# A change to a kernel

A Trainium2 kernel in raw Bass. Each change is traced through the code before it is run; then its result is given, and at the end why.

## The inputs

From the reference program:

~~~python
kernel_name = 'mk_vit_tower_cls_d1_tok_img1024_r4_0a2d14'
~~~

The reference program's inputs, by name, type and shape:

~~~text
x: float32 [64, 3, 96, 96]
cls_tok: float32 [1, 1, 256]
L0_tok_W: float32 [256, 768]
L0_tok_b: float32 [256]
L0_attn_W_key: float32 [256, 256]
L0_attn_W_query: float32 [256, 256]
L0_attn_W_value: float32 [256, 256]
L0_attn_W_proj: float32 [256, 256]
L0_ffn_weight: float32 [256, 256]
L0_ffn_bias: float32 [256]
~~~

## The kernel

This version passes the check below. Parts that the changes do not touch are left out, as marked.

~~~python
from contextlib import ExitStack
import concourse.bass as bass
from concourse import mybir
ACT = mybir.ActivationFunctionType
ALU = mybir.AluOpType
F32 = mybir.dt.float32
F32R = mybir.dt.float32r
BF16 = mybir.dt.bfloat16
F16 = mybir.dt.float16
I32 = mybir.dt.int32
AX_X = mybir.AxisListType.X
IMAGES, CHANNELS, SIDE, PATCH = 64, 3, 96, 16
DIM, HEADS = 256, 16
HEAD = DIM // HEADS
TOKENS = 1 + (SIDE // PATCH) ** 2
PER_GROUP = 3
ROWS = PER_GROUP * TOKENS
GROUPS = -(-IMAGES // PER_GROUP)
PATCH_DIM = CHANNELS * PATCH * PATCH
CHUNKS = PATCH_DIM // 128
HALVES = DIM // 128
EPS = 1e-5
FP8_MAX = 448.0
SCORE_SCALE = (DIM ** -0.5) ** 2 * HEAD ** -0.5
ONES = 1.0 / (DIM ** -0.5) ** 2
MASKED = -(2.0 ** 100)
MASK_ROW = 64
PAIRS = GROUPS // 2
# ... lines 29 to 34 stand in the diff
        def sb(name, shape, dt=F32):
            return ctx.enter_context(nc.sbuf_tensor(name, shape, dt))
        def sem(name):
            return ctx.enter_context(nc.semaphore(name))
        w_tok_sb = sb("w_tok_sb", [128, CHUNKS, DIM])
        w_tok_high = sb("w_tok_high", [128, CHUNKS, DIM], F32R)
# ... lines 41 to 46 stand in the diff
        parity_sb = sb("parity_sb", [128, 2])
        aux_keys_sb = sb("aux_keys_sb", [AUX, HEADS, ROWS])
        aux_keys_bf = sb("aux_keys_bf", [AUX, HEADS, ROWS], BF16)
        aux_queries_sb = sb("aux_queries_sb", [AUX, ROWS])
        aux_bf = sb("aux_bf", [AUX, ROWS], BF16)
        minus_half = sb("minus_half", [128, 1])
# ... lines 53 to 58 stand in the diff
        x_sb = [sb(f"x_sb{p}", [128, CHUNKS, ROWS]) for p in range(2)]
        x_high = [sb(f"x_high{p}", [128, CHUNKS, ROWS], F32R) for p in range(2)]
        x_low = [sb(f"x_low{p}", [128, CHUNKS, ROWS], F32R) for p in range(2)]
        stats = [sb(f"stats{p}", [ROWS, 6]) for p in range(2)]
        mean_var = [sb(f"mean_var{p}", [ROWS, 2]) for p in range(2)]
        var_eps = [sb(f"var_eps{p}", [ROWS, 1]) for p in range(2)]
# ... lines 65 to 70 stand in the diff
        k_low = [sb(f"k_low{p}", [128, HALVES, ROWS], F32R) for p in range(2)]
        q_full = sb("q_full", [128, HALVES, 2, ROWS])
        q_high = [sb(f"q_high{p}", [128, HALVES, 2, ROWS], F32R) for p in range(2)]
        q_low = [sb(f"q_low{p}", [128, HALVES, 2, ROWS], F32R) for p in range(2)]
        v_parts = [sb(f"v_parts{p}", [ROWS, HEADS, PARTS, VW], BF16) for p in range(2)]
        v_rest = sb("v_rest", [ROWS, HEADS, HEAD])
        row_max = sb("row_max", [ROWS, HEADS])
        probs = sb("probs", [ROWS, HEADS, ROWS])
        probs_high = sb("probs_high", [ROWS, HEADS, ROWS], F16)
        probs_low = sb("probs_low", [ROWS, HEADS, ROWS], F16)
# ... lines 81 to 87 stand in the diff
        amax_all = sb("amax_all", [128, 2])
        amax_inv = sb("amax_inv", [128, 2])
        fp8_scale = sb("fp8_scale", [128, 2])
        fp8_unscale = sb("fp8_unscale", [128, 2])
        unscale = sb("unscale", [128, 1])
        w_t = sb("w_t", [128, HALVES * DIM])
        w_magic = sb("w_magic", [128, HALVES * DIM])
        w_sum = sb("w_sum", [128, HALVES * DIM])
        w_fp8 = sb("w_fp8", [128, HALVES, DIM], BF16)
        y_scaled = [sb(f"y_scaled{p}", [ROWS, 2 * DIM]) for p in range(2)]
        y_clip = [sb(f"y_clip{p}", [ROWS, 2 * DIM]) for p in range(2)]
        y_magic = [sb(f"y_magic{p}", [ROWS, 2 * DIM]) for p in range(2)]
        y_sum = [sb(f"y_sum{p}", [ROWS, 2 * DIM]) for p in range(2)]
        y_fp8 = [sb(f"y_fp8{p}", [ROWS, 2, DIM], BF16) for p in range(2)]
        y_fp8_t = [sb(f"y_fp8_t{p}", [128, 4, 112], BF16) for p in range(2)]
        ffn = [sb(f"ffn{p}", [ROWS, 2, DIM], BF16) for p in range(2)]
        result = [sb(f"result{p}", [ROWS, 2, DIM]) for p in range(2)]
        bank = [ctx.enter_context(nc.psum_tensor(f"bank{b}", [128, 512], F32)) for b in range(4)]
        scores = [ctx.enter_context(nc.psum_tensor(f"scores{b}", [128, 2, 512], F32)) for b in range(2)]
        x_loaded = [sem(f"x_loaded{p}") for p in range(2)]
        w_tok_loaded = [sem(f"w_tok_loaded{part}") for part in range(2)]
        row_terms_loaded = sem("row_terms_loaded")
        masks_loaded = sem("masks_loaded")
        consts_loaded = sem("consts_loaded")
        qkv_weights_loaded = sem("qkv_weights_loaded")
        late_weights_loaded = sem("late_weights_loaded")
        w_ffn_loaded = sem("w_ffn_loaded")
        row_add_ready = sem("row_add_ready")
        w_high_ready, w_low_ready = sem("w_high_ready"), sem("w_low_ready")
# ... lines 117 to 122 stand in the diff
        k_high_ready = sem("k_high_ready")
        masks_ready = sem("masks_ready")
        ident_ready = sem("ident_ready")
        tok_done, h_added, stats_done, aggr_done, eps_added, rstd_ready, ln_ready = [
            sem(n) for n in ("tok_done", "h_added", "stats_done", "aggr_done", "eps_added", "rstd_ready", "ln_ready")]
        t1_done, t1_copied, q_done, k_done, v_done, q_copied, k_copied, v_copied = [
            sem(n) for n in ("t1_done", "t1_copied", "q_done", "k_done", "v_done", "q_copied", "k_copied", "v_copied")]
        scores_done, max_ready, mt_done, shift_high, shift_ready, shifted_done, exp_done = [
            sem(n) for n in ("scores_done", "max_ready", "mt_done", "shift_high", "shift_ready", "shifted_done", "exp_done")]
        pv_done, sum_inverted, attn_ready, t2_done, t2_copied, proj_done, h2_added = [
            sem(n) for n in ("pv_done", "sum_inverted", "attn_ready", "t2_done", "t2_copied", "proj_done", "h2_added")]
        stats2_done, aggr2_done, eps2_added, rstd2_ready, normed_ready, amax_ready = [
            sem(n) for n in ("stats2_done", "aggr2_done", "eps2_added", "rstd2_ready", "normed_ready", "amax_ready")]
        col_ready, col_turned, one_ready, row_ready, amax_spread = [
            sem(n) for n in ("col_ready", "col_turned", "one_ready", "row_ready", "amax_spread")]
        scale_step, w_step, w_ready, x_scale_ready = [
            sem(n) for n in ("scale_step", "w_step", "w_ready", "x_scale_ready")]
        y_scaled_done, y_clipped, y_exponent, y_magic_done, y_summed, y_rounded = [
            sem(n) for n in ("y_scaled_done", "y_clipped", "y_exponent", "y_magic_done", "y_summed", "y_rounded")]
        y_turned, y_t_copied, ffn_done, ffn_ready, result_ready = [
            sem(n) for n in ("y_turned", "y_t_copied", "ffn_done", "ffn_ready", "result_ready")]
        stored = [sem(f"stored{p}") for p in range(2)]
        def groups(n):
            return min(n, GROUPS) if isinstance(n, int) else n
        def wait(eng, semaphore, n):
            if not isinstance(n, int) or n > 0:
                eng.wait_ge(semaphore, n)
        def runs(i, lead):
            return not isinstance(i, int) or 0 <= i + lead < GROUPS
        def pass_one(eng, step, after={}):
            for i in range(-3, 3):
                step(i, i % 2)
                if i in after:
                    after[i]()
            with eng.Fori(3, GROUPS - 4, 2) as i:
                step(i, 1)
                step(i + 1, 0)
            for i in range(GROUPS - 3, GROUPS + 2):
                step(i, i % 2)
        def pass_two(eng, step):
            for u in range(3):
                step(u, u % 2, 0)
            with eng.Fori(3, 8, 2) as u:
                step(u, 1, 0)
                step(u + 1, 0, 0)
            step(9, 1, 0)
            step(10, 0, 1)
# ... lines 170 to 173 left out
        def _(sp):
# ... lines 175 to 184 left out
            sp.dma_start(w_q_sb[:, :, :], w_q).then_inc(qkv_weights_loaded, 16)
            sp.dma_start(w_k_sb[:, :, :], w_k).then_inc(qkv_weights_loaded, 16)
            sp.dma_start(w_v_sb[:, :, :], w_v).then_inc(qkv_weights_loaded, 16)
            sp.dma_start(aux_queries_sb[:, :], aux_queries).then_inc(masks_loaded, 16)
            sp.dma_start(aux_keys_sb[:, :, :], aux_keys).then_inc(masks_loaded, 16)
            sp.dma_start(ffn_bias_sb[:, :], ffn_bias).then_inc(late_weights_loaded, 16)
            sp.dma_start(w_proj_sb[:, :, :], w_proj).then_inc(late_weights_loaded, 16)
# ... lines 192 to 201 left out
                else:
                    sp.dma_start(out_rows[2 * u * ROWS:(2 * u + 1) * ROWS, :], result[p][:, 0, :]).then_inc(stored[p], 16)
                    new = IMAGES * TOKENS - (GROUPS - 1) * ROWS
                    sp.dma_start(out_rows[(GROUPS - 1) * ROWS:IMAGES * TOKENS, :],
                                 result[p][ROWS - new:ROWS, 1, :]).then_inc(stored[p], 16)
            pass_two(sp, store)
            sp.wait_ge(stored[0], 6 * 32)
            sp.wait_ge(stored[1], 5 * 32)
        @block.tensor
# ... lines 211 to 217 stand in the diff
                mm.then_inc(t1_done, 1)
            def turn_max(g):
                pe.wait_ge(max_ready, 2 * g + 2)
                wait(pe, h2_added, g - 1)
# ... lines 222 to 227 stand in the diff
                    for n, (xs, ws) in enumerate(products):
                        mm = pe.matmul(bank[2][0:ROWS, 0:DIM], xs[:, c, :], ws[:, c, :],
                                       start=(c == 0 and n == 0), stop=(c == CHUNKS - 1 and n == 2))
                mm.then_inc(tok_done, 1)
            def weighted_values(g, p):
                pe.wait_ge(v_parts_ready, g + 1)
                for b, out_bank in ((0, 3), (1, 0)):
                    pe.wait_ge(probs_low_ready, 2 * g + 1 + b)
                    if b == 0:
                        pe.wait_ge(v_copied, groups(g + 2))
                    else:
                        pe.wait_ge(t1_copied, groups(g + 3))
                    for s in range(8):
                        head = SLOT_HEAD[b * 8 + s]
                        at = (head // 8 * 4 + head % 4) * PARTS * VW
                        for part in (probs_high, probs_low):
                            mm = pe.matmul(bank[out_bank][0:ROWS, at:at + PARTS * VW], part[:, b * 8 + s, :],
                                           v_parts[p][:, head, :, :], start=(part is probs_high), stop=(part is probs_low))
                    mm.then_inc(pv_done, 1)
            def queries_and_keys(g):
                pe.wait_ge(t1_copied, g + 1)
                for w, b, done in ((w_q_sb, 1, q_done), (w_k_sb, 2, k_done)):
                    if b == 1:
                        wait(pe, shift_ready, g)
                    else:
                        wait(pe, h_added, groups(g + 2))
                    for half in range(HALVES):
                        for c in range(HALVES):
                            mm = pe.matmul(bank[b][:, half * ROWS:(half + 1) * ROWS],
                                           w[:, c, half * 128:(half + 1) * 128], ln_t[:, c, :],
# ... lines 258 to 267 stand in the diff
                for c in range(HALVES):
                    mm = pe.transpose(bank[0][:, c * 112:c * 112 + ROWS], attn[:, c * 8:(c + 1) * 8, :],
                                      ident_sb[0:ROWS, 0:ROWS])
                mm.then_inc(t2_done, 1)
            def shifted_scores(g, p):
                pe.wait_ge(shift_ready, g + 1)
                pe.wait_ge(q_low_ready, g + 1)
                products = [(k_high[p], q_high[p]), (k_high[p], q_low[p]), (k_low[p], q_high[p])]
                for b in range(2):
                    for s in range(8):
                        pe.matmul(scores[b][0:ROWS, s // 4, (s % 4) * ROWS:(s % 4 + 1) * ROWS],
                                  aux_keys_bf[:, b * 8 + s, :], aux_bf[:, :],
                                  start=(s % 4 == 0), stop=False, skip_group_check=True)
                    for half in range(HALVES):
                        for n, (ks, qs) in enumerate(products):
                            for j in range(2):
                                r = 32 * (2 * b + j)
                                mm = pe.matmul(scores[b][0:ROWS, j, half * 2 * ROWS:(half + 1) * 2 * ROWS],
                                               ks[r:r + 32, half, :], qs[r:r + 32, half, :, :],
# ... lines 287 to 297 stand in the diff
                pe.wait_ge(k_copied, g + 1)
                for b in range(2):
                    wait(pe, exp_done, 2 * g - 1 + b)
                    for j in range(2):
                        pe.matmul(scores[b][0:ROWS, j, 0:4 * ROWS], aux_bf[MASK_ROW:AUX, :],
                                  aux_keys_bf[MASK_ROW:AUX, 0:4, :], start=True, stop=False, skip_group_check=True)
                    for half in range(HALVES):
                        for j in range(2):
                            r = 32 * (2 * b + j)
                            mm = pe.matmul(scores[b][0:ROWS, j, half * 2 * ROWS:(half + 1) * 2 * ROWS],
                                           q_plain[r:r + 32, half, :], k_parity[r:r + 32, half, :, :],
# ... lines 309 to 318 stand in the diff
                    weighted_values(i - 1, 1 - p)
                if runs(i, 1):
                    queries_and_keys(i + 1)
                if runs(i, -1):
                    turn_attention(i - 1)
                if runs(i, 0):
                    shifted_scores(i, p)
                if runs(i, 1):
# ... lines 327 to 337 stand in the diff
                pe.wait_ge(y_rounded, u + 1)
                turned = bank[p][:, :].bitcast(BF16)
                for k in range(2):
                    for c in range(HALVES):
                        s = (2 * k + c) * 112
                        mm = pe.transpose(turned[:, s:s + ROWS], y_fp8[p][:, k, c * 128:(c + 1) * 128],
                                          ident_bf[0:ROWS, 0:ROWS])
                mm.then_inc(y_turned, 1)
                pe.wait_ge(y_t_copied, u + 1)
                wait(pe, ffn_ready, u - 1)
                for k in range(2):
                    for c in range(HALVES):
# ... lines 350 to 369 stand in the diff
        @block.scalar
        def _(act):
            def round_patches(g, p):
                act.wait_ge(x_loaded[p], (g // 2 + 1) * 16 if isinstance(g, int) else (g + 2 - p) * 8)
                wait(act, tok_done, g - 1)
                act.activation(x_high[p][:, :, :], x_sb[p][:, :, :], ACT.Copy).then_inc(x_high_ready, 1)
# ... lines 376 to 383 stand in the diff
                wait(act, q_low_ready, g)
                src = bank[1][:, 0:HALVES * ROWS].rearrange("p (c t) -> p c t", c=2)
                act.activation(q_plain[:, :, :], src, ACT.Copy)
                for e in range(2):
                    ins = act.activation(q_full[:, :, e, :], src, ACT.Copy, scale=parity_sb[:, e:e + 1])
                ins.then_inc(q_copied, 1)
            def round_values(g, p):
                act.wait_ge(v_done, g + 1)
                wait(act, pv_done, 2 * g - 2)
                act.activation(v_parts[p][:, :, 0, 0:HEAD], bank[3][0:ROWS, 0:DIM].rearrange("p (h d) -> p h d", h=HEADS),
                               ACT.Copy).then_inc(v_high_ready, 1)
# ... lines 395 to 401 stand in the diff
                    act.wait_ge(shifted_done, 2 * g + 1 + b)
                    wait(act, probs_low_ready, 2 * g - 1 + b)
                    wait(act, pv_done, 2 * g - 1 + b)
                    for dst in (probs, probs_high):
                        ins = act.activation(dst[:, b * 8:(b + 1) * 8, :].rearrange("p (j s) t -> p j (s t)", j=2),
                                             scores[b][0:ROWS, :, 0:4 * ROWS], ACT.Exp)
                    ins.then_inc(exp_done, 1)
            def step(i, p):
                if runs(i, 1):
# ... lines 411 to 416 stand in the diff
                    copy_attn_t(i - 1)
                if runs(i, 0):
                    exponentials(i)
                if runs(i, 1):
                    round_values(i + 1, 1 - p)
            def scale_pair(u, p):
                wait(act, y_clipped, u - 1)
                act.activation(y_scaled[p][:, :], normed[:, bass.ds(u * 2, 2), :].rearrange("p g d -> p (g d)"),
                               ACT.Copy, scale=fp8_scale[0:ROWS, 1:2]).then_inc(y_scaled_done, 1)
            def copy_turned(u, p):
                act.wait_ge(y_turned, u + 1)
                wait(act, ffn_done, u - 1)
                turned = bank[p][:, :].bitcast(BF16)[:, 0:448].rearrange("p (s t) -> p s t", s=4)
                act.activation(y_fp8_t[p][:, :, 0:ROWS], turned[:, :, 0:ROWS], ACT.Copy).then_inc(y_t_copied, 1)
            def convert_constants():
                act.wait_ge(consts_loaded, 32)
                act.activation(ident_bf[:, :], ident_sb[:, :], ACT.Copy).then_inc(ident_ready, 1)
                act.wait_ge(masks_loaded, 32)
# ... lines 435 to 440 stand in the diff
                    act.wait_ge(w_tok_loaded[part], 16)
                    act.activation(w_tok_high[:, cs, :], w_tok_sb[:, cs, :], ACT.Copy).then_inc(w_high_ready, 1)
            pass_one(act, step, {-3: round_tok_weights, -2: convert_constants})
            act.wait_ge(x_scale_ready, 1)
            for u in range(2):
                scale_pair(u, u)
            def scale_ahead(u, p, last):
                if not isinstance(u, int) or u + 2 < PAIRS:
                    scale_pair(u + 2, p)
                copy_turned(u, p)
# ... lines 451 to 456 stand in the diff
            for p in range(2):
                pool.memset(v_parts[p][:, :, :, HEAD:VW], 0.0).then_inc(v_zeroed, 1)
            pool.wait_ge(v_zeroed, 2)
            for p in range(2):
                pool.memset(v_parts[p][:, :, 0, HEAD:VW], ONES).then_inc(pool_consts, 1)
            pool.wait_ge(pool_consts, 5)
            def inverse_deviation(g, q, aggr, added, ready):
                pool.wait_ge(aggr, g + 1)
                pool.tensor_tensor(var_eps[q][:, :], mean_var[q][:, 1:2], eps_col[0:ROWS, :], ALU.add).then_inc(added, 1)
                pool.wait_ge(added, g + 1)
                pool.tensor_tensor(rstd[q][:, :], var_eps[q][:, :], minus_half[0:ROWS, :], ALU.pow).then_inc(ready, 1)
            def low_patches(g, p):
                pool.wait_ge(x_high_ready, g + 1)
# ... lines 470 to 475 stand in the diff
                pool.tensor_tensor(q_low[p][:, :, :, :], q_full[:, :, :, :], q_high[p][:, :, :, :].bitcast(F32),
                                   ALU.subtract).then_inc(q_low_ready, 1)
            def low_values(g, p):
                pool.wait_ge(v_middle_ready, g + 1)
                pool.tensor_tensor(v_parts[p][:, :, 2, 0:HEAD], v_rest[:, :, :], v_parts[p][:, :, 1, 0:HEAD],
                                   ALU.subtract).then_inc(v_parts_ready, 1)
            def low_probs(g):
                for b in range(2):
                    pool.wait_ge(exp_done, 2 * g + 1 + b)
                    wait(pool, pv_done, 2 * g - 1 + b)
                    part = slice(b * 8, (b + 1) * 8)
# ... lines 487 to 504 stand in the diff
                wait(pool, y_turned, u - 1)
                pool.tensor_tensor(y_fp8[p][:, :, :].rearrange("p g d -> p (g d)"), y_sum[p][:, :], y_magic[p][:, :],
                                   ALU.subtract).then_inc(y_rounded, 1)
            def add_residual(u, p):
                pool.wait_ge(ffn_ready, u + 1)
                wait(pool, stored[p], (u // 2) * 32 if isinstance(u, int) else (u - p) * 16)
                pool.tensor_tensor(result[p][:, :, :], ffn[p][:, :, :], h[:, bass.ds(u * 2, 2), :], ALU.add).then_inc(result_ready, 1)
            def round_and_add(u, p, last):
                round_pair(u, p)
                if not isinstance(u, int) or u > 1:
                    add_residual(u - 2, p)
            pool.wait_ge(h2_kept, GROUPS)
            pass_two(pool, round_and_add)
            for u in range(PAIRS - 2, PAIRS):
                add_residual(u, u % 2)
        @block.vector
        def _(dve):
            def split_max(g):
                dve.wait_ge(mt_done, g + 1)
                wait(dve, shifted_done, 2 * g)
                dve.tensor_copy(aux_bf[0:HEADS, :], bank[1][0:HEADS, 0:ROWS]).then_inc(shift_high, 1)
# ... lines 526 to 531 stand in the diff
                dve.tensor_tensor(tok[0][:, :], bank[2][0:ROWS, 0:DIM], row_add_sb[:, :], ALU.add).then_inc(h_added, 1)
            def token_statistics(g):
                dve.wait_ge(row_add_ready, 1)
                dve.wait_ge(h_added, g + 1)
                dve.tensor_copy(h[:, bass.ds(g, 1), :].rearrange("p g d -> p (g d)"), tok[0][:, :]).then_inc(h_kept, 1)
                dve.bn_stats(stats[0][:, :], tok[0][:, :]).then_inc(stats_done, 1)
                dve.wait_ge(row_add_ready, 1)
                dve.wait_ge(stats_done, g + 1)
                dve.bn_aggr(mean_var[0][:, :], stats[0][:, :]).then_inc(aggr_done, 1)
            def layernorm(g):
                dve.wait_ge(rstd_ready, g + 1)
                wait(dve, t1_done, g)
                dve.tensor_scalar(ln[:, :], tok[0][:, :], mean_var[0][:, 0:1], rstd[0][:, 0:1],
                                  ALU.subtract, ALU.mult).then_inc(ln_ready, 1)
            def split_keys(g, p):
                dve.wait_ge(k_done, g + 1)
                wait(dve, scores_done, 2 * g)
                wait(dve, shifted_done, 2 * g - 2)
                src = bank[2][:, 0:HALVES * ROWS].rearrange("p (c t) -> p c t", c=2)
                dve.tensor_copy(k_high[p][:, :, :], src).then_inc(k_high_ready, 1)
                for e in range(2):
                    dve.tensor_scalar(k_parity[:, :, e, :], src, parity_sb[:, e:e + 1], None, ALU.mult)
                dve.wait_ge(k_high_ready, g + 1)
                dve.tensor_tensor(k_low[p][:, :, :], src, k_high[p][:, :, :].bitcast(F32), ALU.subtract).then_inc(k_copied, 1)
# ... lines 556 to 558 left out
            def middle_values(g, p):
                dve.wait_ge(v_high_ready, g + 1)
                wait(dve, v_parts_ready, g)
                dve.tensor_tensor(v_rest[:, :, :], bank[3][0:ROWS, 0:DIM].rearrange("p (h d) -> p h d", h=HEADS),
                                  v_parts[p][:, :, 0, 0:HEAD], ALU.subtract).then_inc(v_copied, 1)
                dve.wait_ge(v_copied, g + 1)
                dve.tensor_copy(v_parts[p][:, :, 1, 0:HEAD], v_rest[:, :, :]).then_inc(v_middle_ready, 1)
            def maxima(g):
                wait(dve, mt_done, g)
# ... lines 568 to 572 left out
            def add_attention(g):
                dve.wait_ge(proj_done, g + 1)
                dve.wait_ge(h_kept, g + 1)
                wait(dve, normed_ready, g)
                hg = h[:, bass.ds(g, 1), :].rearrange("p g d -> p (g d)")
                dve.tensor_tensor(tok[1][:, :], bank[1][0:ROWS, 0:DIM], hg, ALU.add).then_inc(h2_added, 1)
# ... lines 579 to 587 left out
            def second_layernorm(g):
                dve.wait_ge(rstd2_ready, g + 1)
                ng = normed[:, bass.ds(g, 1), :].rearrange("p g d -> p (g d)")
                dve.tensor_scalar(ng, tok[1][:, :], mean_var[1][:, 0:1], rstd[1][:, 0:1], ALU.subtract, ALU.mult).then_inc(normed_ready, 1)
                dve.wait_ge(normed_ready, g + 1)
                dve.tensor_reduce(group_amax[:, bass.ds(g, 1)], ng, AX_X, ALU.max, apply_absolute_value=True).then_inc(amax_ready, 1)
            def divide_by_sum(g):
                for b, src_bank in ((0, 3), (1, 0)):
                    dve.wait_ge(pv_done, 2 * g + 1 + b)
                    dst = weighted[:, :, :].rearrange("p (f b q) d -> p f b q d", f=2, b=2)[:, :, b]
                    src = bank[src_bank][0:ROWS, 0:8 * PARTS * VW].rearrange("p (h n d) -> p h d n", h=8, n=PARTS)
                    for f in range(2):
                        ins = dve.tensor_reduce(dst[:, f], src[:, f * 4:(f + 1) * 4], AX_X, ALU.add)
# ... lines 601 to 604 left out
                wait(dve, t2_done, g)
# ... lines 606 to 608 left out
            def step(i, p):
                if runs(i, 2):
                    tokens(i + 2)
                if runs(i, 0):
                    split_max(i)
                if runs(i, -1):
                    divide_by_sum(i - 1)
                if runs(i, 2):
                    token_statistics(i + 2)
                if runs(i, -2):
                    second_statistics(i - 2)
                if runs(i, 1):
                    split_keys(i + 1, 1 - p)
                if runs(i, 2):
# ... lines 623 to 640 stand in the diff
                dve.wait_ge(scale_step, 4 * n + 1)
                dve.reciprocal(amax_inv[:, n:n + 1], amax_all[:, n:n + 1]).then_inc(scale_step, 1)
                dve.wait_ge(scale_step, 4 * n + 2)
                dve.tensor_scalar(fp8_scale[:, n:n + 1], amax_inv[:, n:n + 1], FP8_MAX, FP8_MAX, ALU.mult, ALU.min).then_inc(scale_step, 1)
                dve.wait_ge(scale_step, 4 * n + 3)
                dve.reciprocal(fp8_unscale[:, n:n + 1], fp8_scale[:, n:n + 1]).then_inc(scale_step, 1)
                dve.wait_ge(scale_step, 4 * n + 4)
            def fp8_exponent(magic, value, done):
                dve.tensor_scalar(magic.bitcast(I32), value.bitcast(I32), 0x7F800000, None, ALU.bitwise_and).then_inc(done, 1)
# ... lines 650 to 652 left out
            def largest_weight():
                for part in range(2):
                    cs = slice(part * CHUNKS // 2, (part + 1) * CHUNKS // 2)
                    dve.wait_ge(w_high_ready, part + 1)
                    dve.tensor_tensor(w_tok_low[:, cs, :], w_tok_sb[:, cs, :], w_tok_high[:, cs, :].bitcast(F32),
                                      ALU.subtract).then_inc(w_low_ready, 1)
                dve.wait_ge(row_terms_loaded, 32)
                dve.tensor_tensor(row_add_sb[:, :], row_add_sb[:, :], row_pos_sb[:, :], ALU.add).then_inc(row_add_ready, 1)
                dve.wait_ge(row_add_ready, 1)
                dve.wait_ge(w_ffn_loaded, 16)
# ... lines 663 to 676 stand in the diff
                fp8_magic(w_magic[:, :], w_step)
                dve.wait_ge(w_step, 4)
                dve.tensor_tensor(w_sum[:, :], w_t[:, :], w_magic[:, :], ALU.add).then_inc(w_step, 1)
                dve.wait_ge(w_step, 5)
                dve.tensor_tensor(w_fp8[:, :, :].rearrange("p c d -> p (c d)"), w_sum[:, :], w_magic[:, :],
                                  ALU.subtract).then_inc(w_ready, 1)
            def clip_pair(u, p):
                dve.wait_ge(y_scaled_done, u + 1)
                wait(dve, y_summed, u - 1)
                dve.tensor_scalar(y_clip[p][:, :], y_scaled[p][:, :], FP8_MAX, -FP8_MAX, ALU.min, ALU.max).then_inc(y_clipped, 1)
            def exponents(u, p):
                dve.wait_ge(y_clipped, u + 1)
                wait(dve, y_rounded, u - 1)
# ... lines 690 to 693 left out
            def add_magic(u, p):
                dve.wait_ge(y_magic_done, u + 1)
                dve.tensor_tensor(y_sum[p][:, :], y_clip[p][:, :], y_magic[p][:, :], ALU.add).then_inc(y_summed, 1)
            def unscale_group(u, p, k):
                if k == 0:
                    dve.wait_ge(ffn_done, u + 1)
                    wait(dve, result_ready, u - 1)
                ins = dve.scalar_tensor_tensor(out=ffn[p][:, k, :], in0=scores[p][0:ROWS, 0, k * DIM:(k + 1) * DIM],
                                               scalar=unscale[0:ROWS, 0:1], in1=ffn_bias_sb[:, :],
# ... lines 703 to 712 stand in the diff
            for u in range(2):
                clip_pair(u, u)
            for u in range(1):
                exponents(u, u)
                magic_numbers(u, u)
                add_magic(u, u)
            def round_and_unscale(u, p, last):
                peeled = isinstance(u, int)
                if not last:
# ... lines 722 to 735 left out
def _positions(np):
    d = DIM // 2
# ... lines 738 to 754 left out
def kernel(**inputs):
# ... lines 756 to 761 left out
    rows = np.zeros((IMAGES, TOKENS, PATCH_DIM), np.float32)
    rows[:, 1:] = patches.reshape(IMAGES, TOKENS - 1, PATCH_DIM)
    starts = [min(g * PER_GROUP, IMAGES - PER_GROUP) for g in range(GROUPS)]
    x = np.stack([rows[s:s + PER_GROUP].reshape(ROWS, CHUNKS, 128).transpose(2, 1, 0) for s in starts])
# ... lines 766 to 787 left out
    args.append(nc.dram_tensor("out", (IMAGES, TOKENS, DIM), F32, kind="ExternalOutput").ap())
    vit_block(nc, *args)
    return run_bass_kernel_spmd(nc, [arrays], core_ids=[0]).results[0]["out"]
~~~

## The check

Each version is built for the chip and then run in the instruction-level simulator with its race detector on. The run must end, and the outputs must be finite and agree with the reference within bounds. A version can fail by a data race, a semaphore race, a deadlock, NaN or inf, wrong values, a read of memory that it has not written, or a refusal by the build. The simulator fills memory that was never written with NaN and refuses most reads of bytes that still belong to an earlier tile.

## Change 1, to the kernel above

~~~diff
--- before.py
+++ after.py
@@ -29,6 +29,7 @@
 AUX = MASK_ROW + TOKENS + PER_GROUP
 VW = HEAD + 1
 PARTS = 3
+WARM_UP = 15
 def vit_block(nc, x, w_tok, row_add, row_pos, w_q, w_k, w_v, w_proj, w_ffn, ffn_bias,
               ident, parity, aux_keys, aux_queries, out):
     with ExitStack() as ctx:
@@ -41,6 +42,8 @@
         w_tok_low = sb("w_tok_low", [128, CHUNKS, DIM], F32R)
         w_q_sb, w_k_sb, w_v_sb, w_proj_sb, w_ffn_sb = [
             sb(f"{n}_sb", [128, HALVES, DIM]) for n in ("w_q", "w_k", "w_v", "w_proj", "w_ffn")]
+        w_v_high, w_v_low, w_proj_high, w_proj_low = [
+            sb(n, [128, HALVES, DIM], F32R) for n in ("w_v_high", "w_v_low", "w_proj_high", "w_proj_low")]
         row_add_sb, row_pos_sb, ffn_bias_sb = [sb(f"{n}_sb", [ROWS, DIM]) for n in ("row_add", "row_pos", "ffn_bias")]
         ident_sb = sb("ident_sb", [128, 128])
         ident_bf = sb("ident_bf", [128, 128], BF16)
@@ -53,6 +56,7 @@
         eps_col = sb("eps_col", [128, 1])
         tok = [sb(f"tok{k}", [ROWS, DIM]) for k in range(2)]
         one_row = sb("one_row", [1, 128])
+        warm = sb("warm", [128, 4 * ROWS], BF16)
         h = sb("h", [ROWS, GROUPS, DIM])
         normed = sb("normed", [ROWS, GROUPS, DIM])
         group_amax = sb("group_amax", [ROWS, GROUPS])
@@ -65,6 +69,8 @@
         rstd = [sb(f"rstd{p}", [ROWS, 1]) for p in range(2)]
         ln = sb("ln", [ROWS, DIM])
         ln_t = sb("ln_t", [128, HALVES, ROWS])
+        ln_high = sb("ln_high", [128, HALVES, ROWS], F32R)
+        ln_low = sb("ln_low", [128, HALVES, ROWS], F32R)
         q_plain = sb("q_plain", [128, HALVES, ROWS], F32R)
         k_parity = sb("k_parity", [128, HALVES, 2, ROWS], F32R)
         k_high = [sb(f"k_high{p}", [128, HALVES, ROWS], F32R) for p in range(2)]
@@ -81,7 +87,8 @@
         weighted = sb("weighted", [ROWS, HEADS, VW])
         inv_sum = sb("inv_sum", [ROWS, HEADS])
         attn = sb("attn", [ROWS, HEADS, HEAD])
-        attn_t = sb("attn_t", [128, HALVES, ROWS])
+        attn_high = sb("attn_high", [128, HALVES, ROWS], F32R)
+        attn_low = sb("attn_low", [128, HALVES, ROWS], F32R)
         amax_col = sb("amax_col", [128, 2])
         amax_one = sb("amax_one", [1, 2])
         amax_row = sb("amax_row", [1, 2, 128])
@@ -117,6 +124,8 @@
         x_high_ready, x_low_ready = sem("x_high_ready"), sem("x_low_ready")
         q_high_ready, q_low_ready, v_high_ready, v_rest_ready, v_middle_ready, v_parts_ready, probs_low_ready, pv_summed = [
             sem(n) for n in ("q_high_ready", "q_low_ready", "v_high_ready", "v_rest_ready", "v_middle_ready", "v_parts_ready", "probs_low_ready", "pv_summed")]
+        ln_low_ready, attn_low_ready, v_weights_high, v_weights_ready, proj_weights_high, proj_weights_ready, warm_ready = [
+            sem(n) for n in ("ln_low_ready", "attn_low_ready", "v_weights_high", "v_weights_ready", "proj_weights_high", "proj_weights_ready", "warm_ready")]
         h_kept, h2_kept = sem("h_kept"), sem("h2_kept")
         pool_consts = sem("pool_consts")
         v_zeroed = sem("v_zeroed")
@@ -211,7 +220,7 @@
         def _(pe):
             def turn_layernorm(g):
                 pe.wait_ge(ln_ready, g + 1)
-                wait(pe, t2_copied, g - 2)
+                wait(pe, attn_low_ready, g - 2)
                 for c in range(HALVES):
                     mm = pe.transpose(bank[0][:, c * 112:c * 112 + ROWS], ln[:, c * 128:(c + 1) * 128],
                                       ident_sb[0:ROWS, 0:ROWS])
@@ -222,6 +231,8 @@
                 pe.transpose(bank[1][0:HEADS, 0:ROWS], row_max[:, :], ident_sb[0:ROWS, 0:ROWS]).then_inc(mt_done, 1)
             def patches(g, p):
                 pe.wait_ge(x_low_ready, g + 1)
+                if isinstance(g, int) and g == 1:
+                    pe.wait_ge(h_added, 1)
                 wait(pe, k_copied, g - 1)
                 products = [(x_high[p], w_tok_high), (x_high[p], w_tok_low), (x_low[p], w_tok_high)]
                 for c in range(CHUNKS):
@@ -258,10 +269,15 @@
                                            start=(c == 0), stop=(c == HALVES - 1))
                     mm.then_inc(done, 1)
             def values(g):
+                if isinstance(g, int) and g == 0:
+                    pe.wait_ge(v_weights_ready, 1)
+                pe.wait_ge(ln_low_ready, g + 1)
                 wait(pe, pv_summed, 2 * g - 3)
-                for c in range(HALVES):
-                    mm = pe.matmul(bank[3][0:ROWS, 0:DIM], ln_t[:, c, :], w_v_sb[:, c, :],
-                                   start=(c == 0), stop=(c == HALVES - 1))
+                products = [(ln_high, w_v_high), (ln_high, w_v_low), (ln_low, w_v_high)]
+                for n, (ls, ws) in enumerate(products):
+                    for c in range(HALVES):
+                        mm = pe.matmul(bank[3][0:ROWS, 0:DIM], ls[:, c, :], ws[:, c, :],
+                                       start=(c == 0 and n == 0), stop=(c == HALVES - 1 and n == 2))
                 mm.then_inc(v_done, 1)
             def turn_attention(g):
                 pe.wait_ge(attn_ready, g + 1)
@@ -287,11 +303,13 @@
                                                start=False, stop=(half == 1 and n == 2), skip_group_check=True)
                     mm.then_inc(shifted_done, 1)
             def output_projection(g):
-                pe.wait_ge(t2_copied, g + 1)
+                pe.wait_ge(attn_low_ready, g + 1)
                 wait(pe, q_copied, groups(g + 3))
-                for c in range(HALVES):
-                    mm = pe.matmul(bank[1][0:ROWS, 0:DIM], attn_t[:, c, :], w_proj_sb[:, c, :],
-                                   start=(c == 0), stop=(c == HALVES - 1))
+                products = [(attn_high, w_proj_high), (attn_high, w_proj_low), (attn_low, w_proj_high)]
+                for n, (xs, ws) in enumerate(products):
+                    for c in range(HALVES):
+                        mm = pe.matmul(bank[1][0:ROWS, 0:DIM], xs[:, c, :], ws[:, c, :],
+                                       start=(c == 0 and n == 0), stop=(c == HALVES - 1 and n == 2))
                 mm.then_inc(proj_done, 1)
             def plain_scores(g):
                 pe.wait_ge(q_copied, g + 1)
@@ -309,10 +327,10 @@
                                            start=False, stop=(half == 1), skip_group_check=True)
                     mm.then_inc(scores_done, 1)
             def step(i, p):
-                if runs(i, 1):
-                    turn_layernorm(i + 1)
                 if runs(i, 2):
                     patches(i + 2, p)
+                if runs(i, 1):
+                    turn_layernorm(i + 1)
                 if runs(i, 0):
                     turn_max(i)
                 if runs(i, -1):
@@ -327,11 +345,14 @@
                     values(i + 1)
                 if runs(i, -1):
                     output_projection(i - 1)
+                if isinstance(i, int) and i == -1:
+                    spread_weights_amax()
                 if runs(i, 1):
                     plain_scores(i + 1)
-            def spread_amax(n, rows):
+            def turn_amax(n, rows):
                 pe.wait_ge(col_ready, n + 1)
                 pe.transpose(scores[0][0:1, 0, 0:rows], amax_col[0:rows, n:n + 1], ident_sb[0:rows, 0:rows]).then_inc(col_turned, 1)
+            def spread_amax(n):
                 pe.wait_ge(row_ready, n + 1)
                 pe.matmul(scores[1][:, 0, 0:1], amax_row[:, n, :], one_row[:, 0:1], start=True, stop=True).then_inc(amax_spread, 1)
             def ffn_pair(u, p, last):
@@ -350,20 +371,26 @@
                         mm = pe.matmul(scores[p][0:ROWS, 0, k * DIM:(k + 1) * DIM], y_fp8_t[p][:, 2 * k + c, 0:ROWS],
                                        w_fp8[:, c, :], start=(c == 0), stop=(c == HALVES - 1))
                 mm.then_inc(ffn_done, 1)
+            def turn_weights_amax():
+                turn_amax(0, 128)
+                pe.wait_ge(qkv_weights_loaded, 48)
             def spread_weights_amax():
-                pe.wait_ge(pool_consts, 5)
-                spread_amax(0, 128)
+                spread_amax(0)
                 pe.wait_ge(scale_step, 1)
-                pe.wait_ge(qkv_weights_loaded, 48)
                 pe.wait_ge(masks_ready, 2)
+            def await_projection_weights():
+                pe.wait_ge(proj_weights_ready, 1)
                 pe.wait_ge(ident_ready, 1)
-            def await_projection_weights():
-                pe.wait_ge(late_weights_loaded, 32)
+            pe.wait_ge(warm_ready, 1)
+            for n in range(WARM_UP):
+                pe.matmul(bank[0][0:ROWS, 0:4 * ROWS], warm[:, 0:ROWS], warm[:, :], start=True, stop=True)
+            pe.wait_ge(pool_consts, 5)
             pe.wait_ge(consts_loaded, 32)
             pe.wait_ge(w_high_ready, 2)
             pe.wait_ge(w_low_ready, 2)
-            pass_one(pe, step, {-2: spread_weights_amax, -1: await_projection_weights})
-            spread_amax(1, ROWS)
+            pass_one(pe, step, {-2: turn_weights_amax, -1: await_projection_weights})
+            turn_amax(1, ROWS)
+            spread_amax(1)
             pe.wait_ge(x_scale_ready, 1)
             pe.wait_ge(w_ready, 1)
             pass_two(pe, ffn_pair)
@@ -376,8 +403,9 @@
             def copy_ln_t(g):
                 act.wait_ge(t1_done, g + 1)
                 wait(act, v_done, g)
-                act.activation(ln_t[:, :, :], bank[0][:, 0:224].rearrange("p (c t) -> p c t", c=2)[:, :, 0:ROWS],
-                               ACT.Copy).then_inc(t1_copied, 1)
+                src = bank[0][:, 0:224].rearrange("p (c t) -> p c t", c=2)[:, :, 0:ROWS]
+                act.activation(ln_high[:, :, :], src, ACT.Copy)
+                act.activation(ln_t[:, :, :], src, ACT.Copy).then_inc(t1_copied, 1)
             def copy_queries(g, p):
                 act.wait_ge(q_done, g + 1)
                 wait(act, scores_done, 2 * g)
@@ -395,7 +423,7 @@
             def copy_attn_t(g):
                 act.wait_ge(t2_done, g + 1)
                 wait(act, proj_done, g)
-                act.activation(attn_t[:, :, :], bank[0][:, 0:224].rearrange("p (c t) -> p c t", c=2)[:, :, 0:ROWS],
+                act.activation(attn_high[:, :, :], bank[0][:, 0:224].rearrange("p (c t) -> p c t", c=2)[:, :, 0:ROWS],
                                ACT.Copy).then_inc(t2_copied, 1)
             def exponentials(g):
                 for b in range(2):
@@ -411,6 +439,8 @@
                     copy_ln_t(i + 1)
                 if runs(i, 3):
                     round_patches(i + 3, 1 - p)
+                if isinstance(i, int) and i == -1:
+                    round_value_weights()
                 if runs(i, 1):
                     copy_queries(i + 1, 1 - p)
                 if runs(i, -1):
@@ -435,6 +465,11 @@
                 act.activation(aux_bf[:, :], aux_queries_sb[:, :], ACT.Copy).then_inc(masks_ready, 1)
                 act.activation(aux_keys_bf[:, :, :], aux_keys_sb[:, :, :], ACT.Copy).then_inc(masks_ready, 1)
                 act.wait_ge(pool_consts, 5)
+                act.wait_ge(late_weights_loaded, 32)
+                act.activation(w_proj_high[:, :, :], w_proj_sb[:, :, :], ACT.Copy).then_inc(proj_weights_high, 1)
+            def round_value_weights():
+                act.wait_ge(qkv_weights_loaded, 48)
+                act.activation(w_v_high[:, :, :], w_v_sb[:, :, :], ACT.Copy).then_inc(v_weights_high, 1)
             def round_tok_weights():
                 for part in range(2):
                     cs = slice(part * CHUNKS // 2, (part + 1) * CHUNKS // 2)
@@ -451,6 +486,7 @@
             pass_two(act, scale_ahead)
         @block.gpsimd
         def _(pool):
+            pool.memset(warm[:, :], 0.0).then_inc(warm_ready, 1)
             pool.memset(minus_half[:, :], -0.5).then_inc(pool_consts, 1)
             pool.memset(one_row[:, :], 1.0).then_inc(pool_consts, 1)
             pool.memset(eps_col[:, :], EPS).then_inc(pool_consts, 1)
@@ -470,6 +506,10 @@
                 wait(pool, tok_done, g - 1)
                 pool.tensor_tensor(x_low[p][:, :, :], x_sb[p][:, :, :], x_high[p][:, :, :].bitcast(F32),
                                    ALU.subtract).then_inc(x_low_ready, 1)
+            def low_layernorm(g):
+                pool.wait_ge(t1_copied, g + 1)
+                pool.tensor_tensor(ln_low[:, :, :], ln_t[:, :, :], ln_high[:, :, :].bitcast(F32),
+                                   ALU.subtract).then_inc(ln_low_ready, 1)
             def low_queries(g, p):
                 pool.wait_ge(q_high_ready, g + 1)
                 wait(pool, shifted_done, 2 * g - 2)
@@ -487,18 +527,26 @@
                     pool.tensor_tensor(probs_low[:, part, :], probs[:, part, :], probs_high[:, part, :],
                                        ALU.subtract).then_inc(probs_low_ready, 1)
             def step(i, p):
+                if runs(i, 3):
+                    low_patches(i + 3, 1 - p)
+                if runs(i, 1):
+                    low_layernorm(i + 1)
                 if runs(i, 2):
                     inverse_deviation(i + 2, 0, aggr_done, eps_added, rstd_ready)
                 if runs(i, -2):
                     inverse_deviation(i - 2, 1, aggr2_done, eps2_added, rstd2_ready)
-                if runs(i, 3):
-                    low_patches(i + 3, 1 - p)
+                if isinstance(i, int) and i == -1:
+                    low_weights()
                 if runs(i, 1):
                     low_queries(i + 1, 1 - p)
                 if runs(i, 0):
                     low_probs(i)
                 if runs(i, 1):
                     low_values(i + 1, 1 - p)
+            def low_weights():
+                pool.wait_ge(v_weights_high, 1)
+                pool.tensor_tensor(w_v_low[:, :, :], w_v_sb[:, :, :], w_v_high[:, :, :].bitcast(F32),
+                                   ALU.subtract).then_inc(v_weights_ready, 1)
             pass_one(pool, step)
             def round_pair(u, p):
                 pool.wait_ge(y_summed, u + 1)
@@ -526,6 +574,10 @@
                 dve.wait_ge(shift_high, g + 1)
                 dve.tensor_tensor(aux_bf[32:32 + HEADS, :], bank[1][0:HEADS, 0:ROWS], aux_bf[0:HEADS, :],
                                   ALU.subtract).then_inc(shift_ready, 1)
+            def low_attention(g):
+                dve.wait_ge(t2_copied, g + 1)
+                dve.tensor_tensor(attn_low[:, :, :], bank[0][:, 0:224].rearrange("p (c t) -> p c t", c=2)[:, :, 0:ROWS],
+                                  attn_high[:, :, :].bitcast(F32), ALU.subtract).then_inc(attn_low_ready, 1)
             def tokens(g):
                 dve.wait_ge(tok_done, g + 1)
                 wait(dve, ln_ready, g)
@@ -623,18 +675,23 @@
                     layernorm(i + 2)
                 if runs(i, 1):
                     round_queries(i + 1, 1 - p)
+                if runs(i, -1):
+                    low_attention(i - 1)
                 if runs(i, -2):
                     second_layernorm(i - 2)
+                if isinstance(i, int) and i in inside:
+                    inside[i]()
                 if runs(i, -1):
                     add_attention(i - 1)
                 if runs(i, 1):
                     maxima(i + 1)
                     middle_values(i + 1, 1 - p)
-            def spread_amax(n, rows):
+            def single_amax(n, rows):
                 dve.wait_ge(col_turned, n + 1)
                 dve.tensor_reduce(amax_one[:, n:n + 1], scores[0][0:1, 0, 0:rows], AX_X, ALU.max).then_inc(one_ready, 1)
                 dve.wait_ge(one_ready, n + 1)
                 dve.tensor_scalar(amax_row[:, n, :], one_row[:, :], amax_one[:, n:n + 1], None, ALU.mult).then_inc(row_ready, 1)
+            def spread_amax(n):
                 dve.wait_ge(amax_spread, n + 1)
                 dve.tensor_scalar(amax_all[:, n:n + 1], scores[1][:, 0, 0:1], 1e-12, None, ALU.max).then_inc(scale_step, 1)
             def make_scale(n):
@@ -663,14 +720,21 @@
                 dve.tensor_reduce(amax_col[:, 0:1], w, AX_X, ALU.max, apply_absolute_value=True).then_inc(col_ready, 1)
                 dve.wait_ge(consts_loaded, 32)
                 dve.wait_ge(pool_consts, 5)
+            def largest_weight_row():
+                single_amax(0, 128)
             def spread_largest_weight():
-                spread_amax(0, 128)
+                spread_amax(0)
                 dve.wait_ge(masks_ready, 2)
-            def quantize_weights():
+            def low_projection_weights():
+                dve.wait_ge(proj_weights_high, 1)
+                dve.tensor_tensor(w_proj_low[:, :, :], w_proj_sb[:, :, :], w_proj_high[:, :, :].bitcast(F32),
+                                  ALU.subtract).then_inc(proj_weights_ready, 1)
+            def scale_weights():
                 make_scale(0)
                 dve.tensor_scalar(w_t[:, :], w, fp8_scale[:, 0:1], FP8_MAX, ALU.mult, ALU.min).then_inc(w_step, 1)
                 dve.wait_ge(w_step, 1)
                 dve.tensor_scalar(w_t[:, :], w_t[:, :], -FP8_MAX, None, ALU.max).then_inc(w_step, 1)
+            def quantize_weights():
                 dve.wait_ge(w_step, 2)
                 fp8_exponent(w_magic[:, :], w_t[:, :], w_step)
                 dve.wait_ge(w_step, 3)
@@ -703,10 +767,12 @@
                                                op0=ALU.mult, op1=ALU.add)
                 if k == 1:
                     ins.then_inc(ffn_ready, 1)
-            pass_one(dve, step, {-3: largest_weight, -2: spread_largest_weight, 0: quantize_weights})
+            inside = {-1: spread_largest_weight, 0: scale_weights, 1: quantize_weights}
+            pass_one(dve, step, {-3: largest_weight, -2: largest_weight_row, -1: low_projection_weights})
             dve.wait_ge(amax_ready, GROUPS)
             dve.tensor_reduce(amax_col[0:ROWS, 1:2], group_amax[:, :], AX_X, ALU.max).then_inc(col_ready, 1)
-            spread_amax(1, ROWS)
+            single_amax(1, ROWS)
+            spread_amax(1)
             make_scale(1)
             dve.tensor_tensor(unscale[:, :], fp8_unscale[:, 1:2], fp8_unscale[:, 0:1], ALU.mult).then_inc(x_scale_ready, 1)
             dve.wait_ge(x_scale_ready, 1)
~~~

### Trace

1. Hunks in order.
- `WARM_UP = 15`.
- F32R buffers for w_v and w_proj high/low, plus `warm`, `ln_high`, `ln_low`; `attn_high`/`attn_low` replace `attn_t`.
- Seven new semaphores.
- PE: `turn_layernorm` waits `attn_low_ready`; `patches` moves first and gains an `h_added` wait at g=1; `values` and `output_projection` use three products; the amax spread is split in two; warm-up matmuls go to bank[0].
- ACT: `copy_ln_t` also writes `ln_high`; `copy_attn_t` writes `attn_high`; weight rounding is added.
- Pool: a `warm` memset, `low_layernorm`, `low_weights`, and a new step order.
- DVE: `low_attention`, `low_projection_weights`, and weight scaling moved inside steps through `inside`.

2. Space. ROWS = 111, CHUNKS = 6, GROUPS = 22. Growth per partition is 4×2048 for the weights, 888 for `warm`, 1776 for the ln pair and 888 net for attn, about 11.7 KB. The large items (h and normed 45056, token weights 18432, x buffers 15984, y buffers 16384, probs 14208, aux keys 10656, the rest) come to about 192.7 KB. The Trainium skill's SBUF page gives about 208 KiB usable, or 212992 bytes, so about 20 KB stays free. PSUM is unchanged at eight banks.

3. Warm-up. `warm` is [128, 444] BF16, memset by Pool with `warm_ready`, and PE waits for 1. The output `bank[0][0:ROWS, 0:4 * ROWS]` is 444 fp32, under 512. Every matmul has start and stop true, and the data is finite zeros. The next bank[0] writer is PE's own transpose, in program order; no other engine reads the bank before `t1_done`.

4. Does moving `patches` first lose protection of bank[2]? Formerly `turn_layernorm(i+1)` preceded it, and its `ln_ready` implied that `tokens(i+1)` had read the bank. First trips: step -2 runs patches(0); step -1 runs patches(1), where `wait(pe, k_copied, 0)` is empty, but the new `pe.wait_ge(h_added, 1)` covers tokens(0). Step 0: patches(2) waits k_copied 1, and the K matmul of group 0 itself waited `h_added` 2. Middle trip i=5: patches(7) waits k_copied 6, meaning split_keys(5) has finished; that K matmul waited h_added 7, meaning tokens(6). The last patches(21) at i=19 follows the same rule.

5. `ln_high`. ACT issues `act.activation(ln_high...)` without an increment, then `ln_t` with `.then_inc(t1_copied, 1)`. Is the first write finished when Pool wakes? The PSUM page of the Trainium skill calls the ScalarE queue strict FIFO, and the second activation carries the engine-attached completion; `q_plain` before `q_copied` has the same form and its checked readers depend on it. Overwriting: copy_ln_t(g) waits `v_done` g, values(g-1) waited `ln_low_ready` g, so both Pool's read and PE's reads are past. `queries_and_keys(g-1)` precedes values on PE, so `ln_t` is also free. `ln_low` for group g is written after t1_copied g+1, which followed v_done g.

6. `attn_high`/`attn_low` and bank[0]. `low_attention` waits t2_copied g+1, then reads bank[0] and `attn_high`: one PSUM input and one SBUF input, legal on VectorE. ACT's read is over by then, so the two readers do not collide. Next writer of bank[0]: turn_layernorm(i+2) in step i+1 waits attn_low_ready i, which is low_attention(i-1). The tail deserves a look: in step 21 no turn_layernorm runs, and weighted_values(20) writes bank[0] after turn_attention(19). PE's own output_projection(19) in step 20 waited `attn_low_ready` 20, so DVE has left the bank. `attn_high` reuse: copy_attn_t(g) waits proj_done g, and that projection waited attn_low_ready g. `attn_low` reuse follows through t2_copied.

7. Weights, first writers. `w_v_high`: ACT in step -1 after `qkv_weights_loaded` 48. `w_v_low`: Pool after `v_weights_high`. values(0) waits `v_weights_ready`, with g an integer 0. `w_proj_high`: ACT after step -2, past late_weights_loaded 32 (two DMAs of 16). `w_proj_low`: DVE after step -1; PE waits `proj_weights_ready` after step -1, and the first projection is in step 1. PE's q and k weights are covered by the 48 wait in `turn_weights_amax`, before step -1.

8. Amax of weights. After step -2 PE turns into scores[0]; DVE's `largest_weight_row` reduces it and increments row_ready. In step -1 PE, after values(0), matmuls into scores[1], then waits scale_step 1 and masks_ready 2, then runs plain_scores(0). Both score buffers are read before being overwritten. `one_row` is covered by pool_consts 5 on PE and DVE. DVE's masks_ready wait in step -1 precedes split_max(0) in step 0, which writes aux_bf. scale_step counts 1 to 4 in `make_scale(0)` at step 0; w_step reaches 2 there and `quantize_weights` in step 1 begins at 2. The `w` used by `scale_weights` was already used by the old `quantize_weights`.

9. Is there a cycle in step -1? PE: patches(1), turn_layernorm(0), q/k(0), values(0), spread. q/k needs t1_copied 1 from ACT and h_added 2 from DVE's tokens(1), fed by patches(1). values(0) needs Pool's low_layernorm(0), then inverse_deviation(1), fed by DVE token_statistics(1), then low_weights, fed by ACT before copy_queries(0). DVE blocks on amax_spread only after layernorm(1), split_keys(0) and round_queries(0), all of which precede PE's spread in dependence. maxima(0) needs plain_scores(0), which comes after the spread. No edge returns.

10. A cycle in the middle, i=5? Pool: low_patches(8) needs x_high_ready 9, from ACT after copy_ln_t(6); that needs turn_layernorm(6), whose ln_ready 7 came from DVE step 4 and attn_low_ready 4 from low_attention(3), also DVE step 4. low_layernorm(6) needs the same copy. inverse_deviation(7) then feeds layernorm(7). DVE's low_attention(4) needs t2_copied 5: ACT after copy_queries(6), PE turn_attention(4) after q/k(6). output_projection(4) needs low_attention(4), preceded by round_queries(6), which waits on ACT. The order closes with no loop. In the tail, `runs` gates producer and consumer on the same group.

11. Operands and values. F32R outputs from ACT copy, Pool subtract and DVE subtract match the kinds used for x_high, x_low and k_low. Six matmuls per output, start at n=0,c=0 and stop at n=2,c=1 with n outer: one group each. Only low×low is dropped, a negligible term.

12. The final amax pair keeps turn, reduce, spread in matching order on PE and DVE. Lines 170–184, 192–201 and 601–608 are left out, so SP's x-load waits and the place of attn_ready rest unseen. The riskiest new access is DVE's late read of bank[0]; `wait(pe, attn_low_ready, g - 2)` and `pe.wait_ge(attn_low_ready, g + 1)` close it. No fault was found, so the forecast is a pass.

Verdict before the run: it passes the check (chance of passing: 87 in 100).

### Result

The version passed the check.

## Why change 1 passed

A near version failed with a data race:

~~~text
PsumBankConflict: PSUM bank conflict (core 0): PE WRITE(bank2) and the earlier DVE READ(bank2) both use PSUM bank 2, partitions 0-31, and nothing orders them: the earlier instruction is DVE instruction #5 and engine PE is only synchronized with DVE instructions through #4.
Prior Instruction I-2202 : DVE TensorTensor wait:S[tok_done]>=1 out=[dt.float32@tok0_set:[[256, 111], [1, 256]]] in=[dt.float32@bank2_set:[[512, 111], [1, 256]], dt.float32@row_add_sb_set:[[256, 111], [1, 256]]] op=AluOpType.add  update:S[h_added]++1
[cut]
~~~

From that version to this one:

~~~diff
--- before.py
+++ after.py
@@ -232,4 +232,6 @@
             def patches(g, p):
                 pe.wait_ge(x_low_ready, g + 1)
+                if isinstance(g, int) and g == 1:
+                    pe.wait_ge(h_added, 1)
                 wait(pe, k_copied, g - 1)
                 products = [(x_high[p], w_tok_high), (x_high[p], w_tok_low), (x_low[p], w_tok_high)]
~~~

The version holds because bank 2 stays ordered after `patches(i + 2, p)` was moved ahead of `turn_layernorm(i + 1)` on PE. In the kernel before the change PE first ran `turn_layernorm(0)` in step -1. Its `pe.wait_ge(ln_ready, g + 1)` could pass only after DVE's `tokens(0)` had read bank 2, because DVE issues that layernorm later and it waits, through the statistics, on `h_added`.

With the new order that cover is gone for patches(1). Its only other wait on bank 2, `wait(pe, k_copied, g - 1)`, has n = 0 and emits nothing. From patches(2) on, `k_copied` is at least 1, and the key matmul behind it waited `wait(pe, h_added, groups(g + 2))`, which covers the earlier token read.

The single gap is closed by `if isinstance(g, int) and g == 1:` with `pe.wait_ge(h_added, 1)`. The near version differs only in those two lines. Its message names the DVE read, I-2202, which waits `tok_done` >= 1, adds bank 2 to `row_add_sb` into `tok0` and increments `h_added`: `tokens(0)`. The PE write's id is cut; it is likely the first matmul of patches(1). PE being synchronized only through DVE #4 fits `col_ready`, waited on in `turn_amax(0, 128)`.

The rule, from the PSUM page and the message: a PE write and a DVE read of one bank and quadrant need a semaphore between them. A chip run of the near version: not run.

The trace in hindsight. Step 4 decided it: it asked what the move of `patches` removed, found the `k_copied` wait empty for patches(1), and closed it with the `h_added` wait. The near run confirms that the line is needed. Step 12 named DVE's late read of bank[0] as riskiest; the run exposed bank 2 instead, which step 4 had covered. Recounted: growth 8192 + 888 + 1776 + 888 = 11744 bytes; `h_added` 2 for group 0's keys and 7 for group 5's. Step 12 left SP's x-load waits and the place of `attn_ready` unseen; the pass found no race there in the simulator.

To carry over. When a PE step is moved ahead of another, list what the overtaken step's waits implied for the moved step's PSUM bank, and test the first trips, where a wait of the form `g - 1` is empty.
